# A change to a kernel

A Trainium2 kernel in Tile for eight cores. Each change is traced through the code before it is run; then its result is given, and at the end why.

## The inputs

From the reference program:

~~~python
kernel_name = 'mk_decoder_postln_d1_seqx_r8_bb1ab0'
~~~

The reference program's inputs, by name, type and shape, before any split over the cores:

~~~text
x: bfloat16 [128, 64, 128]
ctx_1024: bfloat16 [128, 64, 128]
L0_attn_norm_scale: bfloat16 [128]
L0_attn_in_w: bfloat16 [128, 512]
L0_attn_in_b: bfloat16 [512]
L0_attn_conv_w: bfloat16 [4, 256]
L0_attn_conv_b: bfloat16 [256]
L0_attn_xproj_w: bfloat16 [256, 96]
L0_attn_dt_w: bfloat16 [64, 256]
L0_attn_dt_b: bfloat16 [256]
L0_attn_A_log: bfloat16 [256, 16]
L0_attn_D: bfloat16 [256]
L0_attn_out_w: bfloat16 [256, 128]
L0_attn_out_b: bfloat16 [128]
L0_xattn_Wq: bfloat16 [128, 128]
L0_xattn_bq: bfloat16 [128]
L0_xattn_Wk: bfloat16 [128, 128]
L0_xattn_bk: bfloat16 [128]
L0_xattn_Wv: bfloat16 [128, 128]
L0_xattn_bv: bfloat16 [128]
L0_xattn_Wo: bfloat16 [128, 128]
L0_xattn_bo: bfloat16 [128]
L0_ffn_w_router: bfloat16 [8, 128]
L0_ffn_wg: bfloat16 [8, 128, 176]
L0_ffn_wu: bfloat16 [8, 128, 176]
L0_ffn_wd: bfloat16 [8, 176, 128]
L0_ffn_wg_s: bfloat16 [128, 176]
L0_ffn_wu_s: bfloat16 [128, 176]
L0_ffn_wd_s: bfloat16 [176, 128]
~~~

## The kernel

This version passes the check below.

~~~python
import ml_dtypes
import numpy as np
import concourse.bass as bass
from concourse import mybir
BF = mybir.dt.bfloat16
F16 = mybir.dt.float16
F32 = mybir.dt.float32
ACT = mybir.ActivationFunctionType
OP = mybir.AluOpType
AX = mybir.AxisListType
T = 64
P = "L0_attn_"
X = "L0_xattn_"
M = "L0_ffn_"
def input_shard_spec():
    ax = ("core_a", "core_b", "hbm")
    return {"x": (ax, None, None), "ctx_1024": (ax, None, None)}
def _consts():
    p = np.arange(128)
    parts = {}
    parts["ident"] = np.eye(128)
    parts["maskb"] = -(p[:, None] % 8 == np.arange(8)[None]).astype(np.float32)
    parts["id64"] = (p[:, None] % 64 == np.arange(64)[None]).astype(np.float32)
    parts["nblk"] = -(p[:, None] // 64 == p[None] // 64).astype(np.float32)
    parts["maskc"] = (p[:, None] // 16 == np.arange(8)[None]).astype(np.float32)
    s0 = np.zeros((128, 128))
    s0[0] = 1
    parts["sel0"] = s0
    ind = np.zeros((128, T, 8))
    for k in range(4):
        ind[k, max(0, 3 - k):] = 1
    ind[32] = 1
    parts["ind"] = ind.reshape(128, -1)
    se = np.zeros((128, 8, 128))
    for e in range(8):
        se[e, e] = 1
    parts["sele"] = se.reshape(128, -1)
    out = []
    for names in (("ident", "maskc", "sel0", "ind", "sele"), ("ident", "maskb", "id64", "nblk")):
        off, cols, o = {}, [], 0
        for k in names:
            off[k] = (o, parts[k].shape[1])
            o += parts[k].shape[1]
            cols.append(parts[k])
        out.append((np.concatenate(cols, 1), off))
    return out
def kernel(tc, ins, outs):
    nc = tc.nc
    out = outs[0]
    V, S, G, PE = nc.vector, nc.scalar, nc.gpsimd, nc.tensor
    x_d, ctx_d = ins["x"], ins["ctx_1024"]
    (arr, off), (arrb, offb) = _consts()
    table = nc.inline_tensor(arr.astype(np.float16))
    tableb = nc.inline_tensor(arrb.astype(ml_dtypes.bfloat16))
    TN = "h (p j) d -> p h j d"
    with tc.sbuf_pool(name="w", bufs=1) as wp, tc.sbuf_pool(name="a", bufs=1) as ap_, \
            tc.psum_pool(name="ps", bufs=1) as pp, \
            tc.tile_pool(name="dr", bufs=1, space=bass.MemoryType.DRAM) as dp, \
            nc.allow_non_contiguous_dma(reason="small per-partition vectors"):
        def W(shape, dt, name):
            return wp.tile(shape, dt, name=name, tag=name)
        def PS(shape=(128, 512), dt=F32, tag="ar"):
            return pp.tile(list(shape), dt, name="ps_" + tag, tag=tag, bufs=1 if tag[0] == "y" else 2)
        def BIG(shape, dt, name):
            return ap_.tile(shape, dt, name=name, tag=name[:3], bufs=3)
        def T2(shape, dt, name):
            return ap_.tile(shape, dt, name=name, tag="t2k", bufs=5)
        def SM(shape, name, bufs=2):
            return ap_.tile(shape, F32, name=name, tag=name, bufs=bufs)
        dma = nc.sync.dma_start
        dma2 = nc.scalar.dma_start
        cst = W([128, arr.shape[1]], F16, "cst")
        cstb = W([128, arrb.shape[1]], BF, "cstb")
        def C(name):
            o, n = off[name]
            return cst[:, o:o + n]
        def CB(name):
            o, n = offb[name]
            return cstb[:, o:o + n]
        def flat(t):
            return t.rearrange("p a c -> p (a c)")
        xt = W([128, 2, 4, 128], BF, "xt")
        dma(out=xt[:], in_=x_d[:, :, :].rearrange("(h b) t d -> h (b t) d", h=2).rearrange(TN, j=4))
        c1 = off["ident"][1] + off["maskc"][1]
        c2 = c1 + off["sel0"][1] + off["ind"][1]
        dma2(out=cst[:, 0:c1], in_=table[:, 0:c1])
        in_w = W([128, 512], BF, "in_w")
        dma(out=in_w[:], in_=ins[P + "in_w"][:, :])
        nsc = W([128, 1], BF, "nsc")
        dma(out=nsc[:], in_=ins[P + "norm_scale"][:].rearrange("(p o) -> p o", o=1))
        cwb = T2([128, 4, 256], BF, "cwb")
        dma(out=cwb[:], in_=ins[P + "conv_w"][:, :].rearrange("k i -> (k i)").partition_broadcast(128).rearrange("p (k i) -> p k i", k=4))
        cw4 = W([4, 256], BF, "cw4")
        G.dma_start(out=cw4[:], in_=ins[P + "conv_w"][:, :])
        ib4 = W([4, 256], BF, "ib4")
        G.dma_start(out=ib4[:], in_=ins[P + "in_b"][0:256].partition_broadcast(4))
        bias_r = W([1, 512], BF, "bias_r")
        G.dma_start(out=bias_r[0:1, 0:256], in_=ins[P + "conv_b"][:].rearrange("(o i) -> o i", o=1))
        G.dma_start(out=bias_r[0:1, 256:512], in_=ins[P + "in_b"][256:512].rearrange("(o i) -> o i", o=1))
        dma(out=cst[:, c1:c2], in_=table[:, c1:c2])
        dma(out=cstb[:], in_=tableb[:, :])
        al = W([128, 256], BF, "al")
        dma(out=al[:], in_=ins[P + "A_log"][:, :].rearrange("(l g) n -> l (g n)", l=16).unsqueeze(1).to_broadcast([16, 8, 256]))
        xw = W([128, 2, 96], BF, "xw")
        dma(out=xw[:], in_=ins[P + "xproj_w"][:, :].rearrange("(p k) c -> p k c", k=2))
        dtw = W([97, 256], BF, "dtw")
        V.memset(dtw[64:96], 0.0)
        dma(out=dtw[0:64], in_=ins[P + "dt_w"][:, :])
        dma(out=dtw[96:97], in_=ins[P + "dt_b"][:].rearrange("(o i) -> o i", o=1))
        Dv = W([128, 2], BF, "Dv")
        dma(out=Dv[:], in_=ins[P + "D"][:].rearrange("(p k) -> p k", k=2))
        ow = W([128, 2, 128], BF, "ow")
        dma(out=ow[:], in_=ins[P + "out_w"][:, :].rearrange("(p k) c -> p k c", k=2))
        brow = W([128, 3, 4, 128], BF, "brow")
        G.memset(brow[:], 0.0)
        for k, nme in enumerate((P + "out_b", X + "bo", X + "bv")):
            dma(out=brow[0:1, k], in_=ins[nme][:].partition_broadcast(4).rearrange("(o a) c -> o a c", o=1))
        wr4 = W([128, 4, 128], BF, "wr4")
        for k, nme in enumerate(("Wq", "Wk", "Wv", "Wo")):
            dma(out=wr4[:, k], in_=ins[X + nme][:, :])
        bqk = W([128, 2], BF, "bqk")
        for k, nme in enumerate(("bq", "bk")):
            dma(out=bqk[:, k:k + 1], in_=ins[X + nme][:].rearrange("(p o) -> p o", o=1))
        ct = W([128, 2, 4, 128], BF, "ct")
        dma(out=ct[:], in_=ctx_d[:, :, :].rearrange("(h b) t d -> h (b t) d", h=2).rearrange(TN, j=4))
        dma(out=cst[:, c2:], in_=table[:, c2:])
        wrt = W([8, 128], BF, "wrt")
        dma(out=wrt[:], in_=ins[M + "w_router"][:, :])
        biasw = W([128, 512], F16, "biasw")
        Dz = [[W([128, 8, 16, 64], F16, f"Dz{h}{w}") for w in range(2)] for h in range(2)]
        Kz = [t[0] for t in Dz]
        def late(h, o, n):
            return Dz[h][1][:].rearrange("p a b c -> p (a b c)")[:, o:o + n].bitcast(BF)
        mo = [0]
        def moe_w(n):
            o = mo[0]
            mo[0] += n * 128
            return late(0, o, n * 128).rearrange("p (a c) -> p a c", c=128)
        mh = W([128, 8], F32, "mh")
        V.memset(mh[:], -0.5)
        def rstd(dst, var, eps):
            n = var.shape[-1]
            tmp = SM([128, n], "rs_t%d" % n)
            V.tensor_scalar(tmp[:], var, eps, None, OP.add)
            G.tensor_tensor(dst, tmp[:], mh[:, :n], OP.pow)
        st = [dict(), dict()]
        G.memzero(biasw[:].bitcast(mybir.dt.uint32))
        for w in range(2):
            for h in range(2):
                G.memzero(Dz[h][w][:].rearrange("p a b c -> p (a b c)").bitcast(mybir.dt.uint32))
        def rms(h):
            sq = T2([128, 4, 128], F32, "sq")
            for j in range(4):
                V.scalar_tensor_tensor(out=sq[:, j], in0=xt[:, h, j], scalar=1.0 / 128, in1=xt[:, h, j],
                                       op0=OP.mult, op1=OP.mult, accum_out=ss[:, h * 4 + j:h * 4 + j + 1])
        pwu = PS(tag="s1")
        for k in range(9):
            PE.matmul(pwu[:], xt[:, 0, 0], flat(xt[:, 0]), start=True, stop=True)
        ss = W([128, 8], F32, "ss")
        rms(0)
        rms(1)
        rs = W([128, 8], F32, "rs")
        V.tensor_scalar(ss[:], ss[:], 1e-6, None, OP.add)
        S.sqrt(rs[:], ss[:])
        V.reciprocal(rs[:], rs[:])
        nscf = W([128, 1], F32, "nscf")
        V.tensor_copy(nscf[:], nsc[:])
        w1 = T2([128, 512], F32, "w1")
        V.tensor_scalar(w1[:], in_w[:], nscf[:, 0:1], None, OP.mult)
        wc = W([128, 4, 256], F16, "wc")
        for k in range(4):
            V.tensor_tensor(wc[:, k], w1[:, 0:256], cwb[:, k], OP.mult)
        wgt = W([128, 256], F16, "wgt")
        V.tensor_copy(wgt[:], w1[:, 256:512])
        V.tensor_tensor(biasw[0:4, 0:256], cw4[:], ib4[:], OP.mult)
        V.tensor_copy(biasw[32:33, :], bias_r[:])
        def pre1(h):
            d = st[h]
            xn = ap_.tile([128, 4, 128], F16, name="xn", tag="tA", bufs=2)
            pt = PS((128, 512), F16, f"y{h}")
            for j in range(4):
                V.tensor_scalar(xn[:, j], xt[:, h, j], rs[:, h * 4 + j:h * 4 + j + 1], None, OP.mult)
                PE.transpose(pt[:, j * 128:(j + 1) * 128], xn[:, j], C("ident"))
            xnT = W([128, 24 + 512], F16, f"xnT{h}")
            V.memset(xnT[:, 0:24], 0.0)
            S.copy(xnT[:, 24:].rearrange("p (tq j b) -> p j b tq", j=4, b=8), pt[:].rearrange("p (j b tq) -> p j b tq", j=4, b=8))
            conv = W([128, 2, 512], F16, f"conv{h}")
            gate = W([128, 2, 512], F16, f"gate{h}")
            for k in range(2):
                pc = PS(tag="ar")
                for q in range(4):
                    PE.matmul(pc[:], wc[:, q, k::2], xnT[:, 8 * q:8 * q + 512], start=(q == 0), stop=False)
                PE.matmul(pc[:], biasw[:, k:256:2], C("ind"), start=False, stop=True)
                S.activation(conv[:, k], pc[:], ACT.Silu)
            d.update(conv=conv, gate=gate, xnT=xnT)
        def pre1g(h):
            d = st[h]
            for k in range(2):
                pg = PS(tag="ar")
                PE.matmul(pg[:], wgt[:, k::2], d["xnT"][:, 24:], start=True, stop=False)
                PE.matmul(pg[:], biasw[:, 256 + k::2], C("ind"), start=False, stop=True)
                S.activation(d["gate"][:, k], pg[:], ACT.Silu)
        def pre2(h):
            d = st[h]
            conv = d["conv"]
            px = PS((96, 512), tag=f"s{h}")
            for k in range(2):
                PE.matmul(px[:], xw[:, k], conv[:, k], start=(k == 0), stop=(k == 1))
            xp = W([97, 512], F16, f"xp{h}")
            V.memset(xp[96:97], 1.0)
            S.copy(xp[0:96], px[:])
            dT = T2([128, 2, 512], F16, "dT")
            scr = d["scr"] = dp.tile([128, 16, 2, 32], F16, name=f"scr{h}", tag=f"scr{h}")
            for k in range(2):
                pd = PS(tag=f"s{h}")
                PE.matmul(pd[:], dtw[:, k::2], xp[:].rearrange("p (w t b) -> p w b t", w=2, b=8), start=True, stop=True)
                S.activation(dT[:, k], pd[:], ACT.Softplus)
                dma(out=scr[:, :, k, :], in_=dT[:, k].rearrange("p (b t) -> p b t", t=32))
            d["dT"] = dT
        def load_dz(h, w):
            src = st[h]["scr"][:, w * 8:(w + 1) * 8].rearrange("(l a) b c t -> l b a (c t)", l=16)
            for l in range(16):
                (dma if w or l % 8 in (0, 1, 3, 5, 6) else G.dma_start)(out=Dz[h][w][l * 8:l * 8 + 8, :, l, :], in_=src[l])
        def pre3a(h):
            d = st[h]
            conv = d["conv"]
            pb = PS((128, 4, 32), tag=f"y{h}")
            for j in range(4):
                for k in range(2):
                    PE.matmul(pb[:, j], conv[:, k, j * 128:(j + 1) * 128], xw[:, k, 64:96], start=(j == 0 and k == 0),
                              stop=(j == 3 and k == 1), skip_group_check=True)
            bc = W([128, 4, 32], F16, f"bc{h}")
            V.tensor_copy(bc[:], pb[:])
            pc = PS(tag="ar")
            for k in range(2):
                PE.matmul(pc[:], xwc[:, k].rearrange("p b n -> p (b n)"), conv[:, k], start=(k == 0), stop=(k == 1))
            Cz = W([128, 64, 8], F16, f"Cz{h}")
            V.tensor_tensor(Cz[:], pc[:].rearrange("p (t b) -> p t b", b=8),
                            C("maskc").unsqueeze(1).to_broadcast([128, 64, 8]), OP.mult)
            d.update(Cz=Cz, bc=bc, Bz=[])
        def pre3(h):
            d = st[h]
            conv = d["conv"]
            uT = T2([128, 2, 512], F16, "uT")
            for k in range(2):
                V.tensor_tensor(uT[:, k].rearrange("p (w t b) -> p w t b", w=2, b=8), conv[:, k].rearrange("p (w t b) -> p w t b", w=2, b=8),
                                d["dT"][:, k].rearrange("p (w b t) -> p w t b", w=2, b=8), OP.mult)
            u = W([128, 4, 256], F16, f"u{h}")
            pu = PS((128, 1024), F16, f"y{h}")
            for j in range(4):
                for k in range(2):
                    PE.transpose(pu[:, j * 256 + k * 128: j * 256 + (k + 1) * 128], uT[:, k, j * 128:(j + 1) * 128], C("ident"))
            S.copy(u[:].rearrange("p j i -> p (j i)"), pu[:])
            d.update(u=u)
        def bz(h, j):
            d = st[h]
            t = ap_.tile([128, 128, 16], F16, name="Bz", tag="Bz", bufs=4)
            d["Bz"].append(t)
            for q in range(2):
                (V if j == 0 else G).tensor_tensor(
                    t[:, q * 64:(q + 1) * 64], C("ident")[:, q * 64:(q + 1) * 64].unsqueeze(2).to_broadcast([128, 64, 16]),
                    d["bc"][:, j, 0:16].unsqueeze(1).to_broadcast([128, 64, 16]), OP.mult)
        def mkucb(h):
            d = st[h]
            cbm = SM([128, 4, 16], "cbm")
            V.tensor_tensor(cbm[:], d["bc"][:, :, 0:16], d["bc"][:, :, 16:32], OP.mult)
            cb = SM([128, 4], "cb")
            V.tensor_reduce(cb[:], cbm[:], AX.X, OP.add)
            ucb = W([128, 4, 256], F16, f"ucb{h}")
            for j in range(4):
                V.tensor_scalar(ucb[:, j], d["u"][:, j], cb[:, j:j + 1], None, OP.mult)
            d["ucb"] = ucb
            d["ssm"] = W([128, 2, 512], F16, f"ssm{h}")
        CH = [(8 * c, 8) for c in range(8)]
        def dA_at(h, t):
            for c, (t0, n) in enumerate(CH):
                if t < t0 + n:
                    return st[h]["dA"][c][:, t - t0]
        def argexp(h, c):
            d = st[h]
            t0, n = CH[c]
            dA = BIG([128, 8, 256], F16, f"dA{h}_{c}")
            d.setdefault("dA", []).append(dA)
            for g2 in range(4):
                k, a0 = g2 // 2, g2 % 2 * 4
                tt = k * 32 + t0 % 32
                pa = PS(tag="ar")
                for q in range(4):
                    a = a0 + q
                    PE.matmul(pa[:, q * 128:(q + 1) * 128], Az[:, a * 2 + k].rearrange("p b n -> p (b n)"),
                              Dz[h][t0 // 32][:, a, :, tt:tt + n], start=(q == 0), stop=(q == 3), skip_group_check=True)
                S.activation(dA[:].rearrange("p t (k l a) -> p k a l t", k=2, l=16)[:, k, a0:a0 + 4],
                             pa[:].rearrange("p (a l t) -> p a l t", a=4, l=16), ACT.Exp)
                yield
        def rec_dbx(h, t):
            d = st[h]
            s = PS((128, 256), F32, f"s{h}")
            j, tl = t // 16, t % 16
            PE.matmul(s[:], d["Bz"][j][:, tl * 8:tl * 8 + 8, :].rearrange("p b n -> p (b n)"), d["u"][:, j], start=True, stop=(t == 0))
            d["s", t] = s
        def rec_step(h, t):
            d = st[h]
            if t < T - 1:
                if t == 0:
                    rec_dbx(h, 0)
                s = d.pop(("s", t))
                if t > 0:
                    PE.matmul(s[:], C("ident"), dA_at(h, t), start=False, stop=True)
                if t + 1 < T - 1:
                    rec_dbx(h, t + 1)
                sl = dA_at(h, t + 1)
                V.tensor_tensor(sl, s[:], sl, OP.mult)
            c, tl = t // 16, t % 16
            if tl == 0:
                py = d["py"] = PS((128, 2, 128), tag=f"y{h}")
                for k in range(2):
                    PE.matmul(py[:, k], dD[:, k], d["conv"][:, k, c * 128:(c + 1) * 128], start=(k == 0), stop=False, skip_group_check=True)
            py = d["py"]
            if tl == 8:
                for k in range(2):
                    PE.matmul(py[:, k], d["ucb"][:, c, k * 128:(k + 1) * 128], C("ident"), start=False, stop=False, skip_group_check=True)
            if t > 0:
                for k in range(2):
                    PE.matmul(py[:, k, tl * 8:tl * 8 + 8], dA_at(h, t)[:, k * 128:(k + 1) * 128], d["Cz"][:, t],
                              start=False, stop=(tl == 15 and k == 1), skip_group_check=True)
            if tl == 15:
                V.tensor_tensor(d["ssm"][:].rearrange("p k (b t) -> p k t b", b=8)[:, :, c * 16:(c + 1) * 16],
                                py[:].rearrange("p k (t b) -> p k t b", b=8),
                                d["gate"][:, :, c * 128:(c + 1) * 128].rearrange("p k (t b) -> p k t b", b=8), OP.mult)
        wT = W([128, 4, 128], BF, "wT")
        Vb = W([128, 8, 16, 2, 9], F16, "Vb")
        kT = T2([128, 16, 64], F16, "kT")
        def kv():
            pw = PS((128, 512), BF, "ar")
            for k in range(4):
                PE.transpose(pw[:, k * 128:(k + 1) * 128], wr4[:, k], CB("ident"))
            S.copy(wT[:].rearrange("p a c -> p (a c)"), pw[:])
            yield
            for h in range(2):
                pt = PS((128, 512), BF, "ar")
                for j in range(4):
                    PE.transpose(pt[:, j * 128:(j + 1) * 128], ct[:, h, j], CB("ident"))
                ctT = ap_.tile([128, 512], BF, name="ctT", tag="tA", bufs=2)
                S.copy(ctT[:].rearrange("p (q j) -> p j q", j=4), pt[:].rearrange("p (j q) -> p j q", j=4))
                yield
                pk = PS(tag="ar")
                PE.matmul(pk[:], wT[:, 1], ctT[:], start=True, stop=True)
                S.activation(kT[:, h * 8:(h + 1) * 8].rearrange("p b k -> p (b k)"), pk[:], ACT.Identity, bias=bqkf[:, 1:2])
                yield
                pv = PS((128, 4, 128), tag="ar")
                PE.matmul(pv[:].rearrange("p a c -> p (a c)"), C("sel0"), brow[:, 2].rearrange("p a c -> p (a c)"), start=True, stop=False, skip_group_check=True)
                for j in range(4):
                    PE.matmul(pv[:, j], ctT[:, j * 128:(j + 1) * 128], wT[:, 2], start=False, stop=(j == 3), skip_group_check=True)
                for b2 in range(2):
                    sl = slice(b2 * 64, (b2 + 1) * 64)
                    S.copy(Vb[sl, h * 4:(h + 1) * 4, :, b2, 0:8], pv[sl].rearrange("p j (a e) -> p j a e", e=8))
                yield
        def layernorm(ps, dst):
            stt = SM([128, 4, 6], "stt")
            mv = SM([128, 4, 2], "mv")
            for j in range(4):
                V.bn_stats(stt[:, j], ps[:, j])
                V.bn_aggr(mv[:, j], stt[:, j])
            rs = SM([128, 4], "lrs")
            rstd(rs[:], mv[:, :, 1], 1e-5)
            for j in range(4):
                V.tensor_scalar(dst[:, j], ps[:, j], mv[:, j, 0:1], rs[:, j:j + 1], OP.subtract, OP.mult)
        def transpose4(src, name, tag):
            pt = PS((128, 512), F16, tag)
            for j in range(4):
                PE.transpose(pt[:, j * 128:(j + 1) * 128], src[:, j], C("ident"))
            o = ap_.tile([128, 512], F16, name=name, tag={"x1T": "tA"}.get(name, name), bufs=2)
            S.copy(o[:].rearrange("p (q j) -> p j q", j=4), pt[:].rearrange("p (j q) -> p j q", j=4))
            return o
        def attn(h):
            d = st[h]
            Y, SS = f"y{h}", f"s{h}"
            pr = PS((128, 4, 128), tag=Y)
            PE.matmul(flat(pr[:]), C("ident"), flat(xt[:, h]), start=True, stop=False, skip_group_check=True)
            PE.matmul(flat(pr[:]), C("sel0"), flat(brow[:, 0]), start=False, stop=False, skip_group_check=True)
            for j in range(4):
                for k in range(2):
                    PE.matmul(pr[:, j], d["ssm"][:, k, j::4], ow[:, k], start=False,
                              stop=(j == 3 and k == 1), skip_group_check=True)
            x1 = ap_.tile([128, 4, 128], F16, name="x1", tag="x1", bufs=2)
            layernorm(pr, x1)
            x1T = transpose4(x1, "x1T", Y)
            pq = PS(tag=Y)
            PE.matmul(pq[:], wT[:, 0], x1T[:], start=True, stop=True)
            qT = ap_.tile([128, 512], F16, name="qT", tag="qT", bufs=2)
            V.tensor_scalar(qT[:], pq[:], bqkf[:, 0:1], 1.0 / np.sqrt(8.0), OP.add, OP.mult)
            at = T2([64, 8, 16, 8], F16, "at")
            for j in range(4):
                mx = ap_.tile([128, 16], BF, name="mx", tag=f"mx{h}", bufs=2)
                po = PS((64, 16, 2, 9), tag=Y)
                for q in range(2):
                    ps_ = PS((128, 8, 64), tag=SS)
                    for b2 in range(2):
                        b = j * 2 + b2
                        PE.matmul(flat(ps_[b2 * 64:(b2 + 1) * 64]), qT[:, b * 64:(b + 1) * 64],
                                  flat(Kz[h][:, b, q * 8:(q + 1) * 8]), start=True, stop=True)
                    mq = mx[:, q * 8:(q + 1) * 8]
                    V.tensor_reduce(mq, ps_[:], AX.X, OP.max)
                    md = ap_.tile([128, 8, 64], BF, name="md", tag=f"md{h}", bufs=2)
                    G.tensor_tensor(md[:], CB("id64").unsqueeze(1).to_broadcast([128, 8, 64]),
                                    mq.unsqueeze(2).to_broadcast([128, 8, 64]), OP.mult)
                    ps_ = PS((128, 8, 64), tag=SS)
                    for a in range(8):
                        for b2 in range(2):
                            b = j * 2 + b2
                            PE.matmul(ps_[b2 * 64:(b2 + 1) * 64, a], Kz[h][:, b, q * 8 + a], qT[:, b * 64:(b + 1) * 64],
                                      start=(a == 0), stop=False, skip_group_check=True)
                    PE.matmul(flat(ps_[:]), CB("nblk"), flat(md[:]), start=False, stop=True, skip_group_check=True)
                    pT = ap_.tile([128, 8, 64], F16, name="pT", tag=f"pT{h}", bufs=2)
                    S.activation(flat(pT[:]), flat(ps_[:]), ACT.Exp)
                    for a in range(8):
                        PE.matmul(po[:, q * 8 + a], pT[:, a], Vb[:, h * 4 + j, q * 8 + a], start=(q + a == 0),
                                  stop=(q == 1 and a == 7), skip_group_check=True)
                    d["pT"] = pT
                rc = ap_.tile([64, 16, 2], F32, name="rc", tag=f"rc{h}", bufs=2)
                V.reciprocal(rc[:], po[:, :, :, 8])
                for b2 in range(2):
                    V.tensor_tensor(at[:, j * 2 + b2], po[:, :, b2, 0:8], rc[:, :, b2].unsqueeze(2).to_broadcast([64, 16, 8]), OP.mult)
                yield
            pt = PS((128, 512), F16, Y)
            for b in range(8):
                PE.transpose(pt[:, b * 64:(b + 1) * 64], at[:, b].rearrange("p a e -> p (a e)"), C("ident")[0:64, 0:64])
            aT = ap_.tile([128, 512], F16, name="aT", tag="tA", bufs=2)
            S.copy(aT[:], pt[:])
            p2 = PS((128, 4, 128), tag=Y)
            PE.matmul(flat(p2[:]), C("ident"), flat(x1[:]), start=True, stop=False, skip_group_check=True)
            PE.matmul(flat(p2[:]), C("sel0"), flat(brow[:, 1]), start=False, stop=False, skip_group_check=True)
            for j in range(4):
                PE.matmul(p2[:, j], aT[:, j::4], wT[:, 3], start=False, stop=(j == 3), skip_group_check=True)
            x2 = ap_.tile([128, 4, 128], F16, name="x2", tag="x2", bufs=2)
            layernorm(p2, x2)
            d["x2"] = x2
            yield
        wrT = W([128, 8], BF, "wrT")
        wgA = moe_w(9)
        wuA = moe_w(9)
        wgB = moe_w(5)
        wuB = moe_w(10)
        wdA = moe_w(9)
        wdB = moe_w(5)
        cwz = [W([128, 512], F16, f"cwz{h}") for h in range(2)]
        def moe(h):
            d = st[h]
            x2 = d["x2"]
            x2T = transpose4(x2, "x2T", f"s{h}")
            pl = PS((128, 4, 8), tag=f"s{h}")
            for j in range(4):
                PE.matmul(pl[:, j], x2T[:, j * 128:(j + 1) * 128], wrT[:], start=(j == 0), stop=(j == 3), skip_group_check=True)
            lg = SM([128, 4, 8], "lg")
            V.tensor_copy(lg[:], pl[:])
            m8 = SM([128, 4, 8], "m8")
            for j in range(4):
                V.max(m8[:, j], lg[:, j])
            ex = SM([128, 4, 8], "ex")
            V.tensor_tensor(ex[:], lg[:], m8[:, :, 0:1].to_broadcast([128, 4, 8]), OP.subtract)
            S.activation(flat(ex[:]), flat(ex[:]), ACT.Exp)
            z = SM([128, 4], "z")
            V.tensor_reduce(z[:], ex[:], AX.X, OP.add)
            V.reciprocal(z[:], z[:])
            msk = SM([128, 4, 8], "msk")
            V.tensor_tensor(msk[:], lg[:], m8[:, :, 1:2].to_broadcast([128, 4, 8]), OP.is_ge)
            V.tensor_tensor(ex[:], ex[:], z[:].unsqueeze(2).to_broadcast([128, 4, 8]), OP.mult)
            V.tensor_tensor(ex[:], ex[:], msk[:], OP.mult)
            z2 = SM([128, 4], "z2")
            V.tensor_reduce(z2[:], ex[:], AX.X, OP.add)
            V.tensor_scalar(z2[:], z2[:], 1e-20, None, OP.add)
            V.reciprocal(z2[:], z2[:])
            cw = ap_.tile([128, 4, 8], F16, name="cw", tag="cw", bufs=2)
            V.tensor_tensor(cw[:], ex[:], z2[:].unsqueeze(2).to_broadcast([128, 4, 8]), OP.mult)
            pt = PS((8, 512), F16, f"s{h}")
            for j in range(4):
                PE.transpose(pt[:, j * 128:(j + 1) * 128], cw[:, j], C("ident"))
            V.tensor_copy(cwz[h][0:8, :], pt[:])
            yield
            xeb = [ap_.tile([128, 4, 512], F16, name="xe", tag="Bz", bufs=4) for _ in range(2)]
            xe = [xeb[e // 4][:, e % 4] for e in range(8)] + [x2T[:]]
            py = PS((128, 4, 128), tag=f"y{h}")
            for j in range(4):
                PE.matmul(py[:, j], x2T[:, j::4], C("ident"), start=(j == 0), stop=False, skip_group_check=True)
            blocks = [(wgA[:, 8], [(wuA[:, 8], 8)], wdA[:, 8]), (wgB[:, 4], [(wuB[:, 8], 8)], wdB[:, 4])]
            for e in range(8):
                blocks.append((wgA[:, e], [(wuA[:, e], e)], wdA[:, e]))
                if e % 2 == 1:
                    k = e // 2
                    blocks.append((wgB[:, k], [(wuB[:, e - 1], e - 1), (wuB[:, e], e)], wdB[:, k]))
            def mkxe(e):
                pb = PS(tag="ar")
                PE.matmul(pb[:], C("sele")[:, e * 128:(e + 1) * 128], cwz[h][:], start=True, stop=True)
                if e % 2 == 0:
                    V.tensor_tensor(xe[e], x2T[:], pb[:], OP.mult)
                else:
                    cb_ = ap_.tile([128, 512], F16, name="cbs", tag="cbs", bufs=2)
                    S.copy(cb_[:], pb[:])
                    V.tensor_tensor(xe[e], x2T[:], cb_[:], OP.mult)
            nx = 0
            for i, (wg, us, wd) in enumerate(blocks):
                pg = PS(tag=f"s{h}")
                PE.matmul(pg[:], wg, x2T[:], start=True, stop=True)
                sg = ap_.tile([128, 512], F16, name="sg", tag="sg", bufs=3)
                if i < 3:
                    S.copy(sg[:, 0:1], st[1]["pT"][:, 7, 63:64])
                S.activation(sg[:], pg[:], ACT.Silu)
                pu = PS(tag="ar")
                for q, (wu, e) in enumerate(us):
                    PE.matmul(pu[:], wu, xe[e], start=(q == 0), stop=(q == len(us) - 1))
                if nx < 8:
                    mkxe(nx)
                    nx += 1
                hd = ap_.tile([128, 512], F16, name="hd", tag="hd", bufs=3)
                V.tensor_tensor(hd[:], pu[:], sg[:], OP.mult)
                for j in range(4):
                    PE.matmul(py[:, j], hd[:, j::4], wd, start=False,
                              stop=(i == len(blocks) - 1 and j == 3), skip_group_check=True)
                yield
            o = W([128, 4, 128], BF, f"o{h}")
            layernorm(py, o)
            every = late(1, h * 4096, 4096).rearrange("p (r f) -> p r f", r=8)
            with tc.collective(replica_groups=[list(range(8))], shared_outs=[every], sems=1) as cc:
                (recv,) = cc.sems
                cc.remote_dma_broadcast_einops(every, flat(o[:]), remote_sem=recv, repeat="R p f -> S p R f")
                cc.wait_inc(recv, 16, acquire=[every])
            dst = out[:, :, :].rearrange("(r h b) t c -> h r (b t) c", r=8, h=2)[h].rearrange("r (p j) c -> p r (j c)", j=4)
            for r in range(0, 8, 2):
                (dma if r % 4 else dma2)(out=dst[:, r:r + 2], in_=every[:, r:r + 2])
            yield
        def run(*gens):
            gens = list(gens)
            while gens:
                for g in list(gens):
                    if next(g, "end") == "end":
                        gens.remove(g)
        alc = W([128, 256], F32, "alc")
        V.tensor_scalar(alc[:], al[:], 85.0, None, OP.min)
        ae = W([128, 16, 16], F32, "ae")
        S.activation(ae[:].rearrange("p g n -> p (g n)"), alc[:], ACT.Exp)
        Az = W([128, 16, 8, 16], BF, "Az")
        for q in range(2):
            G.tensor_tensor(Az[:, q::2], ae[:, q::2].unsqueeze(2).to_broadcast([128, 8, 8, 16]),
                                          CB("maskb").unsqueeze(1).unsqueeze(3).to_broadcast([128, 8, 8, 16]), OP.mult)
        for h in range(2):
            pre1(h)
        xwc = W([128, 2, 8, 16], BF, "xwc")
        V.tensor_copy(xwc[:], xw[:, :, 80:96].unsqueeze(2).to_broadcast([128, 2, 8, 16]))
        for h in range(2):
            pre2(h)
        for w in range(2):
            for h in range(2):
                load_dz(h, w)
        for h in range(2):
            pre3a(h)
        bz(0, 0)
        pre3(0)
        bz(1, 0)
        pre3(1)
        dD = W([128, 2, 128], BF, "dD")
        Dvf = W([128, 2], F32, "Dvf")
        V.tensor_copy(Dvf[:], Dv[:])
        for k in range(2):
            V.tensor_scalar(dD[:, k], CB("ident"), Dvf[:, k:k + 1], None, OP.mult)
        for h in range(2):
            mkucb(h)
        for t in cwz:
            G.memzero(t[:].bitcast(mybir.dt.uint32))
        G.memset(Vb[:], 0.0)
        for b2 in range(2):
            G.memset(Vb[b2 * 64:(b2 + 1) * 64, :, :, b2, 8:9], 1.0)
        bqkf = W([128, 2], F32, "bqkf")
        G.tensor_copy(bqkf[:], bqk[:])
        def moe_weights():
            for t in (wgB, wuB, wdB):
                G.memzero(flat(t[:]).bitcast(mybir.dt.uint32))
            for (dst, dstB, nme) in ((wgA, wgB, "wg"), (wuA, wuB, "wu")):
                src = ins[M + nme][:, :, :].rearrange("e h i -> h e i")
                ss = ins[M + nme + "_s"][:, :]
                dma(out=dst[:, 0:8], in_=src[:, :, 0:128])
                dma(out=dst[:, 8], in_=ss[:, 0:128])
                for par in range(2):
                    if nme == "wg":
                        dma(out=dstB[:, 0:4, par * 64:par * 64 + 48], in_=src[:, par::2, 128:176])
                    else:
                        dma(out=dstB[:, par:8:2, par * 64:par * 64 + 48], in_=src[:, par::2, 128:176])
                dma(out=dstB[:, (4 if nme == "wg" else 8), 0:48], in_=ss[:, 128:176])
            sd = ins[M + "wd"][:, :, :].rearrange("e i h -> i e h")
            sds = ins[M + "wd_s"][:, :]
            dma(out=wdA[:, 0:8], in_=sd[0:128])
            dma(out=wdA[:, 8], in_=sds[0:128])
            for par in range(2):
                dma(out=wdB[par * 64:par * 64 + 48, 0:4], in_=sd[128:176, par::2])
            dma(out=wdB[0:48, 4], in_=sds[128:176])
        def load_kz(h):
            for a in range(16):
                (dma if a % 2 else G.dma_start)(out=Kz[h][a * 8:a * 8 + 8, :, a, :], in_=kT[a * 8:a * 8 + 8, h * 8:(h + 1) * 8])
        def bg(h):
            for c in range(1, len(CH)):
                if c == 2:
                    S.copy(st[h]["gate"][:, :, 0:1], st[h]["dA"][1][:, 0, 0:2].unsqueeze(2))
                    pre1g(h)
                yield from argexp(h, c)
                if c == 4:
                    if h == 0:
                        yield from kv()
                        pt = PS((128, 8), BF, "ar")
                        PE.transpose(pt[:], wrt[:], CB("ident")[0:8, 0:8])
                        S.copy(wrT[:], pt[:])
                    load_kz(h)
        run(argexp(0, 0))
        run(argexp(1, 0))
        LAG = 16
        work = [bg(0), bg(1)]
        for p in range(T + LAG):
            for h in range(2):
                t = p - h * LAG
                if 0 <= t < T:
                    if t % 16 == 0 and t + 16 < T:
                        bz(h, t // 16 + 1)
                    rec_step(h, t)
                    next(work[h], None)
        for w in work:
            for _ in w:
                pass
        moe_weights()
        run(attn(0))
        run(attn(1))
        run(moe(0), moe(1))
~~~

## The check

Each version is built for the chip and then run in the instruction-level simulator with its race detector on. The run must end, and the outputs must be finite and agree with the reference within bounds. A version can fail by a data race, a semaphore race, a deadlock, NaN or inf, wrong values, a read of memory that it has not written, or a refusal by the build. The simulator fills memory that was never written with NaN and refuses most reads of bytes that still belong to an earlier tile. Tile gives a tile its slot at its first write; tiles of one tag take their slots in the order in which the code first writes them, while other ready work may be reordered; a deadlock over slots is found when the kernel is built.

## Change 1, to the kernel above

~~~diff
--- before.py
+++ after.py
@@ -363,8 +363,13 @@
                 V.bn_aggr(mv[:, j], stt[:, j])
             rs = SM([128, 4], "lrs")
             rstd(rs[:], mv[:, :, 1], 1e-5)
-            for j in range(4):
-                V.tensor_scalar(dst[:, j], ps[:, j], mv[:, j, 0:1], rs[:, j:j + 1], OP.subtract, OP.mult)
+            nb = SM([128, 4], "lnb")
+            V.scalar_tensor_tensor(out=nb[:], in0=mv[:, :, 0], scalar=-1.0, in1=rs[:], op0=OP.mult, op1=OP.mult)
+            for j in range(4):
+                if j % 2:
+                    V.tensor_scalar(dst[:, j], ps[:, j], mv[:, j, 0:1], rs[:, j:j + 1], OP.subtract, OP.mult)
+                else:
+                    S.activation(dst[:, j], ps[:, j], ACT.Identity, bias=nb[:, j:j + 1], scale=rs[:, j:j + 1])
         def transpose4(src, name, tag):
             pt = PS((128, 512), F16, tag)
             for j in range(4):
@@ -384,43 +389,55 @@
                               stop=(j == 3 and k == 1), skip_group_check=True)
             x1 = ap_.tile([128, 4, 128], F16, name="x1", tag="x1", bufs=2)
             layernorm(pr, x1)
+            yield
             x1T = transpose4(x1, "x1T", Y)
             pq = PS(tag=Y)
             PE.matmul(pq[:], wT[:, 0], x1T[:], start=True, stop=True)
             qT = ap_.tile([128, 512], F16, name="qT", tag="qT", bufs=2)
             V.tensor_scalar(qT[:], pq[:], bqkf[:, 0:1], 1.0 / np.sqrt(8.0), OP.add, OP.mult)
             at = T2([64, 8, 16, 8], F16, "at")
-            for j in range(4):
-                mx = ap_.tile([128, 16], BF, name="mx", tag=f"mx{h}", bufs=2)
-                po = PS((64, 16, 2, 9), tag=Y)
-                for q in range(2):
-                    ps_ = PS((128, 8, 64), tag=SS)
+            yield
+            def scores(u):
+                j, q = u // 2, u % 2
+                ps_ = PS((128, 8, 64), tag=SS)
+                for b2 in range(2):
+                    b = j * 2 + b2
+                    PE.matmul(flat(ps_[b2 * 64:(b2 + 1) * 64]), qT[:, b * 64:(b + 1) * 64],
+                              flat(Kz[h][:, b, q * 8:(q + 1) * 8]), start=True, stop=True)
+                mx = ap_.tile([128, 8], BF, name="mx", tag=f"mx{h}", bufs=2)
+                V.tensor_reduce(mx[:], ps_[:], AX.X, OP.max)
+                md = ap_.tile([128, 8, 64], BF, name="md", tag=f"md{h}", bufs=2)
+                G.tensor_tensor(md[:], CB("id64").unsqueeze(1).to_broadcast([128, 8, 64]),
+                                mx[:].unsqueeze(2).to_broadcast([128, 8, 64]), OP.mult)
+                return md
+            md = scores(0)
+            yield
+            po = None
+            for u in range(8):
+                j, q = u // 2, u % 2
+                nxt = scores(u + 1) if u < 7 else None
+                ps_ = PS((128, 8, 64), tag=SS)
+                for a in range(8):
                     for b2 in range(2):
                         b = j * 2 + b2
-                        PE.matmul(flat(ps_[b2 * 64:(b2 + 1) * 64]), qT[:, b * 64:(b + 1) * 64],
-                                  flat(Kz[h][:, b, q * 8:(q + 1) * 8]), start=True, stop=True)
-                    mq = mx[:, q * 8:(q + 1) * 8]
-                    V.tensor_reduce(mq, ps_[:], AX.X, OP.max)
-                    md = ap_.tile([128, 8, 64], BF, name="md", tag=f"md{h}", bufs=2)
-                    G.tensor_tensor(md[:], CB("id64").unsqueeze(1).to_broadcast([128, 8, 64]),
-                                    mq.unsqueeze(2).to_broadcast([128, 8, 64]), OP.mult)
-                    ps_ = PS((128, 8, 64), tag=SS)
-                    for a in range(8):
-                        for b2 in range(2):
-                            b = j * 2 + b2
-                            PE.matmul(ps_[b2 * 64:(b2 + 1) * 64, a], Kz[h][:, b, q * 8 + a], qT[:, b * 64:(b + 1) * 64],
-                                      start=(a == 0), stop=False, skip_group_check=True)
-                    PE.matmul(flat(ps_[:]), CB("nblk"), flat(md[:]), start=False, stop=True, skip_group_check=True)
-                    pT = ap_.tile([128, 8, 64], F16, name="pT", tag=f"pT{h}", bufs=2)
-                    S.activation(flat(pT[:]), flat(ps_[:]), ACT.Exp)
-                    for a in range(8):
-                        PE.matmul(po[:, q * 8 + a], pT[:, a], Vb[:, h * 4 + j, q * 8 + a], start=(q + a == 0),
-                                  stop=(q == 1 and a == 7), skip_group_check=True)
-                    d["pT"] = pT
-                rc = ap_.tile([64, 16, 2], F32, name="rc", tag=f"rc{h}", bufs=2)
-                V.reciprocal(rc[:], po[:, :, :, 8])
-                for b2 in range(2):
-                    V.tensor_tensor(at[:, j * 2 + b2], po[:, :, b2, 0:8], rc[:, :, b2].unsqueeze(2).to_broadcast([64, 16, 8]), OP.mult)
+                        PE.matmul(ps_[b2 * 64:(b2 + 1) * 64, a], Kz[h][:, b, q * 8 + a], qT[:, b * 64:(b + 1) * 64],
+                                  start=(a == 0), stop=False, skip_group_check=True)
+                PE.matmul(flat(ps_[:]), CB("nblk"), flat(md[:]), start=False, stop=True, skip_group_check=True)
+                pT = ap_.tile([128, 8, 64], F16, name="pT", tag=f"pT{h}", bufs=2)
+                S.activation(flat(pT[:]), flat(ps_[:]), ACT.Exp)
+                yield
+                if q == 0:
+                    po = PS((64, 16, 2, 9), tag=Y)
+                for a in range(8):
+                    PE.matmul(po[:, q * 8 + a], pT[:, a], Vb[:, h * 4 + j, q * 8 + a], start=(q + a == 0),
+                              stop=(q == 1 and a == 7), skip_group_check=True)
+                d["pT"] = pT
+                md = nxt
+                if q == 1:
+                    rc = ap_.tile([64, 16, 2], F32, name="rc", tag=f"rc{h}", bufs=2)
+                    V.reciprocal(rc[:], po[:, :, :, 8])
+                    for b2 in range(2):
+                        V.tensor_tensor(at[:, j * 2 + b2], po[:, :, b2, 0:8], rc[:, :, b2].unsqueeze(2).to_broadcast([64, 16, 8]), OP.mult)
                 yield
             pt = PS((128, 512), F16, Y)
             for b in range(8):
@@ -601,16 +618,17 @@
                     S.copy(st[h]["gate"][:, :, 0:1], st[h]["dA"][1][:, 0, 0:2].unsqueeze(2))
                     pre1g(h)
                 yield from argexp(h, c)
-                if c == 4:
+                if c == 5:
                     if h == 0:
                         yield from kv()
                         pt = PS((128, 8), BF, "ar")
                         PE.transpose(pt[:], wrt[:], CB("ident")[0:8, 0:8])
                         S.copy(wrT[:], pt[:])
-                    load_kz(h)
+                        load_kz(0)
+                        load_kz(1)
         run(argexp(0, 0))
         run(argexp(1, 0))
-        LAG = 16
+        LAG = 4
         work = [bg(0), bg(1)]
         for p in range(T + LAG):
             for h in range(2):
@@ -624,6 +642,5 @@
             for _ in w:
                 pass
         moe_weights()
-        run(attn(0))
-        run(attn(1))
+        run(attn(0), attn(1))
         run(moe(0), moe(1))
~~~

### Trace

1. Hunks in order.
 - `layernorm`: new tile `nb`, tag `lnb`. Rows j=0,2 go to `S.activation(... Identity, bias, scale)`; j=1,3 stay on Vector.
 - `attn`: four new yields. The score loop becomes `scores(u)` run one unit ahead (tags `s{h}`, `mx{h}`, `md{h}`). `mx` shrinks to [128,8]. `po` (tag `y{h}`) is first written after a yield.
 - `bg`: `kv()` moves from c==4 to c==5, and both `load_kz` calls now sit in bg(0).
 - `LAG` goes from 16 to 4.
 - `run(attn(0), attn(1))` interleaves the two halves.

2. `layernorm` arithmetic. `nb` is mean·(-1)·rs, so Identity(rs·x + nb) equals (x−mean)·rs, which is the Vector form. The Trainium skill states that ACTIVATE computes func(scale·in+bias) with per-partition [P,1] pointers; `nb[:, j:j+1]` and `rs[:, j:j+1]` are fp32 [128,1] in SBUF, with input from PSUM and output to SBUF. `nb` is written whole before the loop, and `mv[:, :, 0]` by `bn_aggr` before that. Both inputs of the added Vector op start at partition 0.

3. Do Scalar and Vector now read one PSUM bank together? `ps` is one bank, and both engines read rows of it. The Trainium skill says that two engines on one bank and quadrant collide even when both only read. Tile, however, serializes same-bank accesses of two engines within a tensor, and `ps` is one pool tile. The writes to `dst[:, j]` are disjoint. This costs time only.

4. Space. The `w` pool sums to about 131,040 bytes per partition, of which Dz is 65,536. The `a` pool: t2k 10,240; dA0 and dA1 24,576; tA 2,048; Bz 16,384; x1, qT, x2, x2T 8,192; cw 128; cbs 2,048; sg and hd 6,144; mx 128; md 4,096; pT 4,096; rc 512; small tiles 2,112 plus 64 for `lnb`. That is 80,768. The total is near 211,808 against about 208 KiB, so it fits by about 1.1 KiB with 32-byte padding. `mx` at 16 bytes pads to the same 32 as before.

5. Does `load_kz(1)`, now in bg(0), overwrite Dz[1][0] before argexp(1, 3) is written in the code? `Kz[1]` is `Dz[1][0]`, read by chunks c=0..3. bg(0) takes 4 nexts per chunk: c=1 is nexts 1–4, c=5 is 17–20. `kv` has 7 yields, nexts 21–27. Next 28, at p=27, ends `kv` and runs both loads. Half 1 starts at p=4, so its c=3 is its nexts 9–12, p=12..15. All readers of Dz[1][0] precede p=27 in code order, and Tile tracks the write-after-read. With the old LAG of 16, half 1's c=3 would be at p=24..27, half 0 going first at p=27; the reduction to 4 is what makes this placement right. `kT` is filled for both halves by `kv` before either load.

6. Are dA chunks present when `rec_step` indexes them? Chunk c is needed at t=8c−1. Half 0: c=1 is written at t=0..3, c=2 at 4..7, c=5 at 16..19, c=6 at p=27..30 (needed at 47), c=7 at 31..34 (needed at 55). Half 1 has no `kv`, so c=6 is at its t=20..23 and c=7 at 24..27. `gate` for each half is emitted at its t=4, before its first use at t=15.

7. Can the dA slots (3 per half) and the two shared `ar` banks deadlock? Chunk c reuses the slot of chunk c−3, so c=5 of half 0, emitted at p=16, waits for rec_step(0,23). That step needs chunk 3 (emitted p=8..11) and no later `ar` tile. Half 1's c=6 at p=24 waits for rec_step(1,31), which writes into chunk 4, emitted p=16..19. Half 1's c=7 at p=28 waits for rec_step(1,39), which needs chunk 5, emitted p=20..23. Half 0's c=6, g2 onward, queues behind it; only rec_step(0,47) needs chunk 6.
 Does rec_step(1,39) need rec_step(0,47)? The s, y and dA tags are per half; only `Bz` is shared, taken up next. Without that link every chain leads to earlier code.

8. `Bz` has four slots. Order of first writes: (0,0), (1,0), (0,1) at p=0, (1,1) at p=4, (0,2) at p=16, (1,2) at p=20, (0,3) at p=32, (1,3) at p=36. (0,2) takes the slot of (0,0), last read by `rec_dbx(0,15)` in step 14. (1,2) takes (1,0), released at p=18. (0,3) waits for `rec_dbx(0,31)`, (1,3) for `rec_dbx(1,31)` at p=34. Each release lies before its claim, so step 7's remaining link is absent and no cycle forms.

9. `attn` pipelining. `scores(0)` takes an s bank, freed by `tensor_reduce`. In trip u=0, `scores(1)` takes the next, then the second `ps_` takes another, freed by Exp. No bank waits on a later instruction of its own trip. `md` has two slots: in trip 0, md(0) and md(1) live; in trip 1, md(2) is first written after md(0)'s `nblk` matmul of trip 0. In the last trip `nxt` is None and md(7) came from trip 6. `mx` is read by GpSimd and freed.

10. `po`: written for q=0 at even u, kept across the yield to odd u, start only at q+a==0, stop at q=1, a=7. Does another start clear its bits during that yield? The other half writes y1/s1, and this half's `scores` and `ps_` use s banks, so the y bank is private. The previous `y` tile, `pq`, is read by `qT` before the first `po`; the earlier `po` is read by `rc` and `at` in the same trip where q==1. The partition halves of `ps_` occupy distinct quadrants, so each score start clears only its own.

11. Tiles shared by the interleaved halves: x1, qT, x2 have 2 slots, one live per half. tA is taken by x1T(0), x1T(1), aT(0), aT(1), each x1T freed by its `pq` matmul. t2k holds at(0) and at(1) of 5, earlier users being done. lnb, mv, stt and lrs die inside `layernorm`. `st[1]["pT"]`, read in `moe`, is the u=7 tile, never replaced. `d["x2"]` is set before `moe` starts.

12. Weighing. No race, stale read or slot cycle came out. The riskiest new access is `load_kz(1)` inside bg(0), writing Dz[1][0]; `LAG = 4` closes it, since chunk 3 of half 1 is written by p=15 and the load comes at p=27. The tight space and the `ar` queue are the residual risks. The forecast is that the version passes.

Verdict before the run: it passes the check (chance of passing: 87 in 100).

### Result

The version passed the check.

## Why change 1 passed

A near version read memory that it had not written, or went out of bounds:

~~~text
concourse.bass_interp.WorkerFailure: Worker process crashed during simulation: 1 (exit code 1), 2 (exit code 1), 3 (exit code 1), 4 (exit code 1), 5 (exit code 1), 6 (exit code 1), 7 (exit code 1), 8 (exit code 1)
Worker 1 raised RuntimeError: Attempt to read data for sbuf tensor kT_209 (id: 41) accessed memory that's potentially conflicting with
- w1_196 (line 67, id: 36)
(The other workers' errors are in this exception's `raised`, and on stderr.)
~~~

From that version to this one:

~~~diff
--- before.py
+++ after.py
@@ -619,5 +619,5 @@
                     pre1g(h)
                 yield from argexp(h, c)
-                if c == 4:
+                if c == 5:
                     if h == 0:
                         yield from kv()
@@ -625,5 +625,6 @@
                         PE.transpose(pt[:], wrt[:], CB("ident")[0:8, 0:8])
                         S.copy(wrT[:], pt[:])
-                    load_kz(h)
+                        load_kz(0)
+                        load_kz(1)
         run(argexp(0, 0))
         run(argexp(1, 0))
~~~

The easiest place to break was the read of `kT` in `load_kz`. `kv()` fills `kT` in two parts, half 0 and then half 1, and it runs only inside bg(0), one yield per trip.

With `LAG = 4`, the near version called `load_kz(h)` from each generator at c==4. In bg(0), next 17 (p=16) starts `kv`, so the half-1 write of `kT` falls on next 22, p=21. In bg(1), next 17 falls at p=20 and reads `kT[.., 8:16]` one trip earlier. Those bytes still belonged to an earlier `t2k` tile, and the message names `kT_209` against `w1_196`. The message does not print which load read them. By this count it is half 1's, since `load_kz(0)` comes after the half-0 write of `kT` in the same generator.

Here both loads follow `yield from kv()` inside `if h == 0:`. The half-1 write is at p=25 and the loads are at p=27, so the order no longer depends on the lag. That nesting is the cure. By the same count, c==4 with both loads nested would also be in order (not run).

The other side also holds. Half 1 last reads `Dz[1][0]` for chunk 3 at p=12..15, before `load_kz(1)` overwrites it. The deciding rule comes from the message and the stated checker: most reads of bytes that still belong to an earlier tile are refused, the read of `kT` in `load_kz` among them.

The trace in hindsight. Step 5 decided it, with "`kT` is filled for both halves by `kv` before either load" and the count p=27 against p=12..15.

Step 4: "about 131,040" is low. The `w` pool adds up to 131,328 bytes, for a total of 212,096, which leaves about 700 bytes rather than "about 1.1 KiB".

Step 7: "only rec_step(0,47) needs chunk 6" is wrong, since steps 47 to 55 use it. "every chain leads to earlier code" holds only for where a chain ends: chunk 5 of half 0, written at p=16, first waits for rec_step(0,23), which comes later in the code but needs only chunk 3, written at p=8..11.

The pass settles for the build that the slots form no deadlock and that the space fits. It says nothing about the chip.

To carry over. When the lag between two interleaved generators is cut, recount in trips where one generator produces a tile that the other reads, and check that the last write precedes the first read in code order. Check also that the last reader of any tile being rewritten in place, as `load_kz(1)` rewrites `Dz[1][0]`, comes before its overwrite.
